# A change to a kernel

A Trainium2 kernel in raw Bass. Each change is traced through the code before it is run; then its result is given, and at the end why.

## The inputs

From the reference program:

~~~python
kernel_name = 'mk_gnn_resnorm_d1_gnn_r32_035ac2'
_drawn_inputs = setup_inputs
def setup_inputs(seed: int=0):
    np.random.seed(seed)
    _w = jnp.asarray
    def _rec_inputs():
        import jax
        import jax.numpy as jnp
        _gk = jax.random.key(seed)
        x = -0.000202 + 1 * jax.random.normal(jax.random.fold_in(_gk, 1), (50000, 128), jnp.float32)
        src = jax.random.randint(jax.random.fold_in(_gk, 2), (25000,), 0, 50000, jnp.int32)
        dst = jax.random.randint(jax.random.fold_in(_gk, 3), (25000,), 0, 50000, jnp.int32)
        _o = jnp.argsort(dst, stable=True)
        src = src[_o]
        dst = dst[_o]
        edge_weight = jax.random.uniform(jax.random.fold_in(_gk, 12), (25000,), jnp.float32, 0.0, 0.999998)
        return (x, src, dst, edge_weight)
    x, src, dst, edge_weight = _rec_inputs()
    def _L0_gnn_setup():
        import jax, jax.numpy as jnp
        import numpy as np
        N, E, H = (50000, 25000, 128)
        LN_EPS = 1e-05
        def layer_norm(x, gamma, beta):
            mu = jnp.mean(x, axis=-1, keepdims=True)
            var = jnp.mean((x - mu) ** 2, axis=-1, keepdims=True)
            return (x - mu) * jax.lax.rsqrt(var + LN_EPS) * gamma + beta
        key = jax.random.key(seed)
        ks = jax.random.split(key, 8)
        sc = 1.0 / np.sqrt(2 * H)
        return {'x': jax.random.normal(ks[0], (N, H), dtype=jnp.float32), 'edge_index': jax.random.randint(ks[1], (2, E), 0, N, dtype=jnp.int64), 'edge_weights': jax.random.uniform(ks[2], (E,), dtype=jnp.float32), 'msg_w': jax.random.normal(ks[3], (2 * H, H), dtype=jnp.float32) * sc, 'msg_b': jnp.zeros((H,), jnp.float32), 'msg_g': jnp.ones((H,), jnp.float32), 'msg_beta': jnp.zeros((H,), jnp.float32), 'upd_w': jax.random.normal(ks[4], (2 * H, H), dtype=jnp.float32) * sc, 'upd_b': jnp.zeros((H,), jnp.float32), 'upd_g': jnp.ones((H,), jnp.float32), 'upd_beta': jnp.zeros((H,), jnp.float32), 'gate_w': jax.random.normal(ks[5], (H, 1), dtype=jnp.float32) / np.sqrt(H), 'gate_b': jnp.zeros((1,), jnp.float32)}
    _L0_gnn_all = _L0_gnn_setup()
    _L0_gnn_in = {k: v for k, v in _L0_gnn_all.items() if k in ('msg_w', 'msg_b', 'msg_g', 'msg_beta', 'upd_w', 'upd_b', 'upd_g', 'upd_beta', 'gate_w', 'gate_b')}
    del _L0_gnn_all
    return {'x': x, 'src': src, 'dst': dst, 'edge_weight': edge_weight, 'L0_gnn_msg_w': _L0_gnn_in['msg_w'], 'L0_gnn_msg_b': _L0_gnn_in['msg_b'], 'L0_gnn_msg_g': _L0_gnn_in['msg_g'], 'L0_gnn_msg_beta': _L0_gnn_in['msg_beta'], 'L0_gnn_upd_w': _L0_gnn_in['upd_w'], 'L0_gnn_upd_b': _L0_gnn_in['upd_b'], 'L0_gnn_upd_g': _L0_gnn_in['upd_g'], 'L0_gnn_upd_beta': _L0_gnn_in['upd_beta'], 'L0_gnn_gate_w': _L0_gnn_in['gate_w'], 'L0_gnn_gate_b': _L0_gnn_in['gate_b']}
def setup_inputs(seed=0):
    import zlib
    import numpy as np
    out = dict(_drawn_inputs(seed))
    spreads = {'L0_gnn_msg_b': (0.0, 0.8),
     'L0_gnn_msg_g': (1.0, 0.6),
     'L0_gnn_msg_beta': (0.0, 0.8),
     'L0_gnn_upd_b': (0.0, 0.1),
     'L0_gnn_upd_g': (1.0, 0.2),
     'L0_gnn_upd_beta': (0.0, 0.298)}
    factors = {}
    for name, (base, spread) in spreads.items():
        noise = np.random.default_rng([zlib.crc32(name.encode()), seed]).standard_normal(out[name].shape)
        drawn = base * np.exp(spread * noise) if base else spread * noise
        out[name] = jnp.asarray(drawn.astype(out[name].dtype))
    for name, factor in factors.items():
        out[name] = (out[name] * factor).astype(out[name].dtype)
    return out
~~~

## The kernel

This version passes the check below. Parts that the changes do not touch are left out, as marked.

~~~python
from contextlib import ExitStack
import concourse.bass as bass
import numpy as np
from concourse import mybir
ALU = mybir.AluOpType
ACT = mybir.ActivationFunctionType
AX = mybir.AxisListType
F32 = mybir.dt.float32
I32 = mybir.dt.int32
BF16 = mybir.dt.bfloat16
P = 128
T = 4
LN_EPS = 1e-05
COUNT_EPS = 1e-08
REACH = 9
HALF = P // 2
SPAN = (T - 1) * HALF + P
FAR = float(1 << 20)
# ... lines 19 to 21 left out
HEAD = 2
SLOTS = 4
ROW = P + 1
def tiles(ap):
    return ap.rearrange("p (t h) -> p t h", h=P)
class Step:
    def __init__(self, c, m=None, unroll=1):
        self.c, self.m, self.unroll = c, m, unroll
    def back(self, n):
        return Step(self.c - n, self.m, self.unroll)
    def over(self, n):
        return Step(self.c // n, self.m, self.unroll // n if self.m is not None else 1)
    def at(self, a=1, b=0):
        return a * self.c + b if self.m is None else self.m * (a * self.unroll) + (a * self.c + b)
    def inside(self, low, high):
        return self.m is not None or low <= self.c < high
# ... lines 38 to 40 left out
def gnn_kernel(nc, x, src, dst, edge_weight, msg_w, msg_b, msg_g, msg_beta,
               upd_w, upd_b, upd_g, upd_beta, gate_w, gate_b, consts, out):
    N, H = x.shape
    E, = src.shape
    ET = -(-E // P)
# ... lines 46 to 49 left out
    NK = NB // 2
    assert NB == 2 * NK and NK == EG and EG % 2 == 1
    WT = NB * T
# ... lines 53 to 57 left out
    C_IDENT, C_IOTA, C_PLACE, C_BOUND, C_BOUNDC, C_TBASE, C_BASE, C_PART, C_LIMIT, C_WIN, C_END = const_columns(WT)
    with ExitStack() as ctx:
        def sb(name, shape, dt=F32):
            return ctx.enter_context(nc.sbuf_tensor(name, shape, dt))
        def psum(name):
            return ctx.enter_context(nc.psum_tensor(name, [P, 512], F32))
        def sem(name):
            return ctx.enter_context(nc.semaphore(name))
        rows_dram = nc.dram_tensor("rows_scratch", [MSG0 + NB * BN, ROW], F32, kind="Internal").ap()
        const_in = sb("const_in", [P, C_END])
        ident = const_in[:, C_IDENT:C_IDENT + P]
# ... lines 69 to 73 left out
        weights = sb("weights", [P, 4, P])
# ... lines 75 to 78 left out
        gate_bias = sb("gate_bias", [P, 1])
# ... lines 80 to 95 left out
        window = [sb(f"window{s}", [P, T * ROW]) for s in range(4)]
# ... lines 97 to 123 left out
        def sel_out(n):
            return (ps_h, ps_x, ps_t)[n // 3][:, n % 3 * ROW:(n % 3 + 1) * ROW]
        def u_tile(j, n):
            return ps_u[:, (j // 2) * 512 + (j % 2) * ROW:][:, 0:n]
        u_by_bank = ps_u[:].rearrange("p (a c) -> p a c", a=2)[:, :, 0:2 * ROW].rearrange(
            "p a (t h) -> p a t h", h=ROW)
        u_gates = u_by_bank[:, :, :, P:ROW]
        w_mean = sb("w_mean", [P, 4])
        bias_in = sb("bias_in", [P, 2, P])
        bias_mean = sb("bias_mean", [P, 2])
        upd_bias = sb("upd_bias", [P, P])
# ... lines 135 to 137 left out
        gate_b_in = sb("gate_b_in", [P, 1])
        halo_i = sb("halo_i", [P, 2, P + 2 * REACH], I32)
        halo = sb("halo", [P, 2, P + 2 * REACH])
        next_i = sb("next_i", [P, 2], I32)
        first_next = sb("first_next", [P, 2])
        first = sb("first", [P, 2])
        src_i = sb("src_i", [P, 2, P], I32)
        src_f = sb("src_f", [P, 2, P])
# ... lines 146 to 153 stand in the diff
        odd_sum = sb("odd_sum", [P, 1])
        sel = sb("sel", [P, 2, 2 * T * P])
        sel_rhs = sb("sel_rhs", [P, 2, ROW])
        fine = sb("fine", [P, 2 * T])
        fine_out = sb("fine_out", [P, 2 * T, P])
        starts = sb("starts", [P, 2 * T])
        ends = sb("ends", [P, T])
        block_start = sb("block_start", [P, 1])
# ... lines 162 to 172 stand in the diff
        block_starts_ready, starts_T, starts_ready = sem("block_starts_ready"), sem("starts_T"), sem("starts_ready")
        pads_stored = sem("pads_stored")
        met, weight_T, zeros_ready, sum_chain = sem("met"), sem("weight_T"), sem("zeros_ready"), sem("sum_chain")
        general_copied, slot_seen = sem("general_copied"), sem("slot_seen")
        general_gathered = [[sem(f"general_{side}{s}") for s in range(2)] for side in ("src", "dst")]
        group_loaded, group_hot, group_summed = sem("group_loaded"), sem("group_hot"), sem("group_summed")
        block_summed, sums_read, sums_ready, sums_stored = (
            sem("block_summed"), sem("sums_read"), sem("sums_ready"), sem("sums_stored"))
        walk_sems = []
        def walk_sem(name):
            walk_sems.append(sem(name))
            return walk_sems[-1]
        gathered = [[sem(f"gathered_{side}{s}") for s in range(SLOTS)] for side in ("src", "dst")]
# ... lines 186 to 206 left out
        def wait(eng, semaphore, value):
            if not (isinstance(value, int) and value <= 0):
                eng.wait_ge(semaphore, value)
        def walk(eng, step, last_lag, unroll=2):
            count = (NK - 1 - last_lag - 2) // unroll
# ... lines 212 to 214 left out
            with eng.Fori(0, count) as m:
                for c in range(start, start + unroll):
                    step(Step(c, m, unroll))
            for c in range(NK - 1, NK + last_lag):
                step(Step(c))
        def edge(task, at, lag):
            g = at.back(lag)
            if g.inside(HEAD, EG):
                task(g)
        def node(task, at, lag, b):
            k = at.back(lag)
            if k.inside(0, NK):
                task(k, b)
        def all_edges(eng, task):
            for g in range(3):
                task(Step(g))
            with eng.Fori(0, (EG - 3) // 2) as m:
                for c in range(3, 5):
                    task(Step(c, m, 2))
        def meet(eng, n):
            eng.drain().then_inc(met, 1)
            eng.wait_ge(met, 5 * n)
            eng.drain()
        def restart(eng, n):
            meet(eng, 2 * n - 1)
            if eng is nc.sync:
                for s in walk_sems:
                    eng.sem_clear(s)
            meet(eng, 2 * n)
# ... lines 244 to 267 stand in the diff
                             (next_i[full - 1:full, 1:2], row(dst, (ET - 1) * P, 1)),
                             (halo_i[1:P, 0, 0:REACH], before[0:P - 1]),
                             (halo_i[0:full, 1, 0:REACH], before[P - 1:]),
                             (halo_i[full:full + 1, 1, 0:REACH], row(dst, (ET - 1) * P - REACH, REACH)),
                             (halo_i[:, 0, REACH + P:], after[0:P]),
# ... lines 273 to 280 stand in the diff
            sp.wait_ge(pads_stored, 16 * len(pads))
            def block_rows(t, q, half=None):
                first_row = LAST if isinstance(q, int) and q == NB - 1 else q * BN
                if half is None:
                    return t[bass.ds(first_row, BN), :].rearrange("(j p) h -> p j h", p=P)
                return t[bass.ds(first_row + half * (BN // 2), BN // 2), :].rearrange("(j p) h -> p j h", p=P)
            def load_x(k, b):
                slot = 2 * (k.c % 2) + b
                wait(sp, y_ready, k.at(2, b - 3))
# ... lines 290 to 292 left out
            def pair_ready(k):
                wait(sp, u_done, k.at(4, -4))
# ... lines 295 to 297 left out
                else:
                    later = k.back(-1)
                    sp.wait_ge(rows_stored[later.c % 2], later.over(2).at(16, 16))
            def load_window(k, b, at):
                slot = 2 * (k.c % 2) + b
                for i in range(2):
                    sp.dma_start(window[slot][FIXED:P, :].rearrange("p (a i h) -> p i a h", i=2, h=ROW)[:, i],
                                 rows_dram[bass.ds(at + i * HALF, 2 * P), :].rearrange(
                                     "(a p) h -> p a h", p=P)[0:P - FIXED]).then_inc(win_loaded[slot], 16)
            def load_node_rows(k, b):
                slot = 2 * (k.c % 2) + b
                for i in range(2):
                    sp.dma_start(window[slot][:].rearrange("p (i a h) -> p i a h", i=2, h=ROW)[:, i],
# ... lines 311 to 317 left out
            def store_rows(g):
                sp.wait_ge(rows_ready, g.at(1, 1))
                sp.dma_start(rows_dram[bass.ds(g.at(BN, EDGE0), BN), :].rearrange("(j p) h -> p j h", p=P),
                             msg_rows[g.c % 2][:].rearrange("p (j h) -> p j h", h=ROW)).then_inc(
                                 rows_stored[g.c % 2], 16)
            def step(at, by_window=True):
                node(load_x, at, 2, 1)
                node(store_out, at, 4, 0)
                edge(store_rows, at, 0)
# ... lines 327 to 339 left out
            def sum_by_node():
# ... lines 341 to 345 left out
                with sp.Fori(0, NB) as q:
                    with sp.Fori(0, EG) as g:
                        sp.wait_ge(group_summed, q * EG + g + 1)
                        sp.dma_start(window[0][:].rearrange("p (j h) -> p j h", h=ROW),
                                     rows_dram[bass.ds(g * BN + EDGE0, BN), :].rearrange(
                                         "(j p) h -> p j h", p=P)).then_inc(group_loaded, 16)
                    sp.wait_ge(sums_ready, q + 1)
# ... lines 353 to 372 stand in the diff
                sp.wait_ge(rows_stored[s], 16 * ((EG + 1 - s) // 2))
        @block.gpsimd
        def _(pool):
            def gather_rows(rows, j, offsets):
                return nc.gpsimd.indirect_dma_start(rows[:, j * P:(j + 1) * P], None, x,
                                                    bass.IndirectOffsetOnAxis(ap=offsets, axis=0))
            def gather(g):
                s = g % SLOTS
                for side, read in enumerate((src_in, dst_in)):
                    wait(pool, read, g - SLOTS + 1)
                    for j in range(side * T, (side + 1) * T):
                        gather_rows(pair_rows[s], j, gather_idx[:, g, j:j + 1]).then_inc(gathered[side][s], 16)
            def gather_again(g):
                s = g.c % 2
                wait(pool, src_in, g.at(1, -1))
                wait(pool, dst_in, g.at(1, -1))
# ... lines 389 to 398 left out
            with is_general(pool):
                for side in range(2):
                    for s in range(SLOTS):
                        pool.wait_ge(gathered[side][s], 16 * T)
                restart(pool, 1)
                all_edges(pool, gather_again)
                restart(pool, 2)
            for g in range(SLOTS, EG):
                gather(g)
# ... lines 408 to 423 stand in the diff
                nc.scalar.copy(xsT[g.c % 2][:], ps_xs[:]).then_inc(xsT_ready, 1)
            def xdT_of(g):
                act.wait_ge(dst_in, g.at(1, 1))
                wait(act, z_done, g.at(1, -1))
                nc.scalar.copy(xdT[g.c % 2][:], ps_xd[:]).then_inc(xdT_ready, 1)
# ... lines 429 to 440 left out
            def emT_of(g):
                act.wait_ge(zn_back, g.at(1, 1))
                wait(act, mup_done, g.at(1, -1))
                nc.scalar.activation(emT[g.c % 2][:], ps_xs[:], ACT.Relu, bias=columns[:, 1:2],
                                     scale=columns[:, 0:1]).then_inc(emT_ready, 1)
            def xT_of(k, b):
                act.wait_ge(x_in, k.at(2, b + 1))
                wait(act, u_done, k.at(4, 2 * b - 2))
                nc.scalar.copy(xT[b][:], ps_x[:]).then_inc(xT_ready, 1)
# ... lines 450 to 460 left out
            def gates(k, b):
                act.wait_ge(u_done, k.at(4, 2 * b + 2))
                if k.m is None:
                    wait(act, gate_chain, k.at(4, 2 * b - 3))
                nc.scalar.activation(gate_exp[b][:].rearrange("p (a t) -> p a t", a=2).unsqueeze(3), u_gates,
                                     ACT.Exp, bias=gate_bias[:], scale=-1.0).then_inc(gate_exp_ready, 1)
# ... lines 467 to 473 left out
            def u_norm(k, b, a):
                if a == 0:
                    act.wait_ge(u_rstd_ready, k.at(2, b + 1))
                    wait(act, un_in, k.at(2, b - 1))
# ... lines 478 to 485 left out
            def hT_of(k, b):
                act.wait_ge(un_in, k.at(2, b + 1))
                wait(act, h_back, k.at(2, b - 1))
# ... lines 489 to 492 left out
                nc.scalar.activation(y_ln[b][:], y_small[b][:, 4], ACT.Ln, bias=LN_EPS / 4,
                                     scale=1.0 / P).then_inc(y_ln_ready, 1)
# ... lines 495 to 510 stand in the diff
                node(first_norms, at, 4, 1)
                node(other_norms, at, 4, 1)
# ... lines 513 to 533 left out
                edge(emT_of, at, 0)
                node(u_ln_of, at, 3, 1)
                node(gates, at, 3, 1)
# ... lines 537 to 549 stand in the diff
            def tile(t, j):
                return t[:, j * P:(j + 1) * P]
            def table_transposes(i, table, ps):
                pe.wait_ge(table_in, i + 1)
# ... lines 554 to 560 stand in the diff
            pe.wait_ge(sel_ready, 1)
            for n in range(2 * T):
                for c in range(2):
# ... lines 564 to 566 left out
            pe.wait_ge(params_ready, 1)
            def mean_weights():
                table_transposes(3, mean_weight, ps_u[:, 256:512])
            def general_and_starts():
# ... lines 571 to 573 left out
                nc.tensor.transpose(ps_t[0:1, 0:P], block_start[:], ident).then_inc(starts_T, 1)
            def bias(bank, rows):
                nc.tensor.matmul(bank, ones_bf[:], rows[:].rearrange("p t h -> p (t h)"),
                                 start=True, stop=False, skip_group_check=True)
            def pair_side(g, side, bank, rows, landed):
                s = g.c % len(rows)
                pe.wait_ge(landed[side][s], g.over(len(rows)).at(16 * T, 16 * T))
                for j in range(T):
                    last = nc.tensor.transpose(tile(bank, j), tile(rows[s], side * T + j), ident)
                return last
            def src_transposes(g, rows=pair_rows, landed=gathered):
                wait(pe, emT_ready, g.at())
                pair_side(g, 0, ps_xs, rows, landed).then_inc(src_in, 1)
            def dst_transposes(g, rows=pair_rows, landed=gathered):
                wait(pe, xdT_ready, g.at())
                pair_side(g, 1, ps_xd, rows, landed).then_inc(dst_in, 1)
            def message(g):
                pe.wait_ge(xsT_ready, g.at(1, 1))
                pe.wait_ge(xdT_ready, g.at(1, 1))
                wait(pe, rows_ready, g.at())
                bias(ps_z[:], msg_bias)
                for j in range(T):
                    nc.tensor.matmul(tile(ps_z, j), tile(xsT[g.c % 2], j), w_src, start=False, stop=False,
                                     skip_group_check=True)
                    last = nc.tensor.matmul(tile(ps_z, j), tile(xdT[g.c % 2], j), w_dst, start=False, stop=True,
                                            skip_group_check=True)
                last.then_inc(z_done, 1)
            def message_transposes(g):
                pe.wait_ge(zn_ready, g.at(1, 1))
                for j in range(T):
                    last = nc.tensor.transpose(tile(ps_xs, j), tile(zn[g.c % 2], j), ident)
                last.then_inc(zn_back, 1)
            def message_update(g):
                pe.wait_ge(emT_ready, g.at(1, 1))
                for j in range(T):
                    last = nc.tensor.matmul(tile(ps_z, j), tile(emT[g.c % 2], j), u_msg, start=True, stop=True)
                last.then_inc(mup_done, 1)
            def x_transposes(k, b):
                slot = 2 * (k.c % 2) + b
                pe.wait_ge(x_loaded[slot], k.over(2).at(16, 16))
                wait(pe, xT_ready, k.at(2, b))
# ... lines 615 to 617 left out
            def update(k, b, a):
# ... lines 619 to 622 left out
                wait(pe, un_ready, k.at(4, 2 * b - 1 + a))
# ... lines 624 to 634 left out
            def update_transposes(k, b):
                pe.wait_ge(un_ready, k.at(4, 2 * b + 2))
                wait(pe, hT_ready, k.at(2, b))
                for j in range(T):
                    last = nc.tensor.transpose(tile(ps_t, j), tile(un[b], j), ident)
                last.then_inc(un_in, 1)
            def back_transposes(k, b):
                pe.wait_ge(hT_ready, k.at(2, b + 1))
                wait(pe, y_ready, k.at(2, b))
                for j in range(T):
                    last = nc.tensor.transpose(tile(ps_h, j), tile(hT[b], j), ident)
                last.then_inc(h_back, 1)
            def general_edge(g):
                src_transposes(g, general_rows, general_gathered)
                dst_transposes(g, general_rows, general_gathered)
                message(g)
                message_transposes(g)
                message_update(g)
            def head(between=()):
                g = Step(0)
                src_transposes(g)
                dst_transposes(g)
                message(g)
                for task in between[0:1]:
                    task()
                message_transposes(g)
                message_update(g)
                dst_transposes(Step(1))
# ... lines 663 to 676 stand in the diff
                edge(message_update, at, 1)
                edge(src_transposes, at, 0)
                node(first_update, at, 3, 0)
# ... lines 680 to 682 left out
                edge(message, at, 0)
# ... lines 684 to 688 left out
                edge(message_transposes, at, 0)
            def sum_by_node():
                banks = (ps_t[:], xT[0][:]), (ps_x[:, 0:T], xT[0][:, 0:T])
                with pe.Fori(0, NB) as q:
# ... lines 693 to 695 left out
                    with pe.Fori(0, EG) as g:
                        pe.wait_ge(group_hot, q * EG + g + 1)
                        for i in range(T):
                            for j in range(T):
                                nc.tensor.matmul(tile(ps_t, j), tile(sum_hot[i], j),
                                                 window[0][:, i * ROW:i * ROW + P],
# ... lines 702 to 704 left out
                        last.then_inc(group_summed, 1)
                    for bank, zeros in banks:
                        last = nc.tensor.matmul(bank, ones[:], zeros, start=False, stop=True, skip_group_check=True)
# ... lines 708 to 713 stand in the diff
                last.then_inc(weight_T, 1)
                all_edges(pe, general_edge)
                pe.wait_ge(zeros_ready, 1)
# ... lines 717 to 722 stand in the diff
            links = [0]
            def link(instruction):
                links[0] += 1
# ... lines 726 to 741 stand in the diff
            for s in range(4):
                v.memset(window[s][0:1, :].rearrange("p (j h) -> p j h", h=ROW)[:, :, P:ROW], ALWAYS)
            dve.wait_ge(pads_ready, 4)
            dve.wait_ge(keys_loaded, 16 * 6)
            here = halo[:, :, REACH:REACH + P]
            v.tensor_copy(src_f[:], src_i[:]).then_inc(table_in, 1)
            link(v.tensor_copy(here, halo_i[:, :, REACH:REACH + P]))
            v.scalar_tensor_tensor(dst_idx_f[:], here, FAR, here, ALU.is_lt, ALU.mult).then_inc(table_in, 1)
            v.tensor_copy(first[:], halo[:, :, REACH:REACH + 1].rearrange("p c a -> p (c a)")).then_inc(table_in, 1)
            for i in range(2):
                dve.wait_ge(table_T, i + 1)
# ... lines 753 to 770 stand in the diff
            for i in range(3):
# ... lines 772 to 777 stand in the diff
                link(v.scalar_tensor_tensor(bias_sum[:, i], bias_part[:, i], mask[i], bias_sum[:, i - 1],
                                            ALU.mult, ALU.add))
            v.tensor_copy(msg_bias[:], bias_sum[:, 2].unsqueeze(1).to_broadcast([P, T, P])).then_inc(params_ready, 1)
            dve.wait_ge(edges_loaded, 16 * 12)
            v.tensor_copy(first_next[:], next_i[:])
            v.tensor_copy(sel_rhs[:, :, 0:P], here)
            v.tensor_copy(sel_rhs[:, :, P:ROW], const_in[:, C_TBASE:C_TBASE + 2].unsqueeze(2))
            link(v.memset(first[0:1, 0:1], -1.0))
            bound = const_in[:, C_BOUND:C_BOUND + 2 * T * P]
            for c in range(2):
                last = v.tensor_scalar(sel[:, c], bound, first_next[:, c:c + 1], None, ALU.is_le)
            link(last)
            for c in range(2):
                last = v.scalar_tensor_tensor(sel[:, c], bound, first[:, c:c + 1], sel[:, c], ALU.is_gt, ALU.mult)
# ... lines 792 to 816 stand in the diff
                v.tensor_tensor(odd[:, 0], here, halo[:, :, REACH + 1:REACH + 1 + P], ALU.is_gt)
                link(v.tensor_tensor(odd[:, 1], here, halo[:, :, 2 * REACH:2 * REACH + P], ALU.is_equal))
                v.memset(odd[:, 2], 0.0)
                link(v.scalar_tensor_tensor(odd[:, 1], here, FAR, odd[:, 1], ALU.is_lt, ALU.mult))
                dve.wait_ge(sel_done, 1)
                for n in range(2 * T):
                    last = v.tensor_scalar(fine_out[:, n], sel_out(n)[:, 0:P],
# ... lines 824 to 829 stand in the diff
                steps = const_in[:, C_WIN:C_WIN + T]
                v.tensor_tensor(ends[:], starts[:, T:2 * T], steps, ALU.subtract)
                link(v.tensor_tensor(starts[:, 0:T], starts[:, 0:T], steps, ALU.subtract))
                link(v.tensor_reduce(block_start[:], starts[:, 0:T], AX.X, ALU.min))
                link(v.tensor_scalar(ends[:], ends[:], float(P - FIXED), block_start[:], ALU.subtract, ALU.is_gt))
                v.tensor_copy(odd[0:NB, 2, 0, 0:T], ends[0:NB])
                link(v.tensor_tensor(odd[0:NB, 2, 1, 0:1], block_start[0:NB], const_in[0:NB, C_LIMIT:C_LIMIT + 1],
                                     ALU.is_gt))
                v.tensor_reduce(odd_sum[:], odd[:].rearrange("p a b c -> p (a b c)"), AX.X, ALU.add).then_inc(
                    odd_ready, 1)
                v.tensor_scalar(block_start[:], block_start[:], float(EDGE0), None, ALU.add).then_inc(
                    block_starts_ready, 1)
            def general_and_starts():
                dve.wait_ge(odd_done, 1)
                link(v.tensor_scalar(general[:], ps_u[:, 1023:1024], 1.0, None, ALU.min))
# ... lines 845 to 847 left out
            def by_row(column):
                return column.unsqueeze(2).to_broadcast([P, T, P])
            def z_norm(g):
                dve.wait_ge(z_rstd_ready, g.at(1, 1))
                wait(dve, zn_back, g.at(1, -1))
                v.tensor_tensor(tiles(zn[g.c % 2][:]), tiles(ps_z[:]), by_row(z_rstd[:]), ALU.mult).then_inc(
                    zn_ready, 1)
            def rows(g):
                dve.wait_ge(mup_done, g.at(1, 1))
                wait(dve, rows_stored[g.c % 2], g.over(2).at(16))
                r = msg_rows[g.c % 2][:].rearrange("p (j h) -> p j h", h=ROW)
                v.tensor_tensor(r[:, :, 0:P], tiles(ps_z[:]), by_row(weight_col[:, bass.ds(g.at(T), T)]), ALU.mult)
                v.tensor_copy(r[:, :, P:ROW], dst_col[:, bass.ds(g.at(T), T)].unsqueeze(2)).then_inc(rows_ready, 1)
            def one_hots(k, b):
                slot = 2 * (k.c % 2) + b
                dve.wait_ge(win_loaded[slot], k.over(2).at(32, 32))
                wait(dve, u_done, k.at(4, 2 * b - 2))
                w = window[slot][:].rearrange("p (j h) -> p j h", h=ROW)
                v.scalar_tensor_tensor(tiles(onehot[b][:]), w[:, :, P:ROW].to_broadcast([P, T, P]),
                                       block_base[:, bass.ds(k.at(2, b), 1)], tiles(iota_block),
                                       ALU.subtract, ALU.is_equal).then_inc(hot_ready, 1)
            def residual(k, b):
                gates = gate_small[b]
                dve.wait_ge(gate_chain, k.at(4, 2 * b + 2))
                v.scalar_tensor_tensor(gates[:, 2], gates[:, 1], 2.0, gates[:, 1], ALU.add, ALU.mult).then_inc(
# ... lines 873 to 884 left out
            def small_sums(y_block, gate_block):
                if gate_block is not None:
                    n, c = gate_block
                    dve.wait_ge(gate_exp_ready, n.at(2, c + 1))
                    v.tensor_scalar(gate_small[c][:, 0], gate_exp[c][:], 2.0, 1.0, ALU.mult, ALU.add).then_inc(
                        gate_chain, 1)
                if y_block is not None:
# ... lines 892 to 895 left out
                    v.scalar_tensor_tensor(small[:, 1], gate_small[b][:, 2], P * LN_EPS / 4, stats[:, :, 2],
                                           ALU.mult, ALU.add).then_inc(y_chain, 1)
# ... lines 898 to 900 left out
                if y_block is not None:
                    dve.wait_ge(y_chain, k.at(8, 4 * b + 3))
                    v.scalar_tensor_tensor(small[:, 2], small[:, 0], P / 4.0, small[:, 0], ALU.mult, ALU.mult)
                    v.tensor_tensor(small[:, 3], small[:, 1], stats[:, :, 5], ALU.add).then_inc(y_chain, 1)
                    v.scalar_tensor_tensor(small[:, 5], small[:, 0], -0.5, stats[:, :, 1],
                                           ALU.mult, ALU.add).then_inc(y_mean_ready, 1)
                    dve.wait_ge(y_chain, k.at(8, 4 * b + 4))
                    v.tensor_tensor(small[:, 4], small[:, 2], small[:, 3], ALU.add).then_inc(y_var_ready, 1)
# ... lines 909 to 913 left out
            def result(k, b):
                dve.wait_ge(y_rstd_ready, k.at(2, b + 1))
                dve.wait_ge(y_mean_ready, k.at(2, b + 1))
                wait(dve, out_stored[b], k.at(16))
                for j in range(T):
                    cols = slice(j * P, (j + 1) * P)
                    last = v.tensor_scalar(out_rows[b][:, cols], y[b][:, cols], y_small[b][:, 5, j:j + 1],
                                           y_rstd[b][:, j:j + 1], ALU.subtract, ALU.mult)
                last.then_inc(out_ready, 1)
            def whole_edge(g):
                z_norm(g)
                rows(g)
            def head(between=()):
                z_norm(Step(0))
# ... lines 928 to 937 stand in the diff
                node(result, at, 4, 0)
                node(y_halves, at, 4, 1)
                node(one_hots, at, 2, 0)
                edge(rows, at, 0)
# ... lines 942 to 947 left out
            def sum_by_node():
                v.memset(xT[0][:], 0.0).then_inc(zeros_ready, 1)
                for j in range(T):
                    last = v.tensor_scalar(iota_block[0:1, j * P:(j + 1) * P], iota_row[0:1, :], float(j * P), None,
                                           ALU.add)
                link(last)
                for j in range(T):
                    v.tensor_scalar(block_nodes[:, j * P:(j + 1) * P], iota_row, float(j * P), None, ALU.add)
                    last = v.tensor_scalar(node_col[:, j:j + 1], const_in[:, C_TBASE:C_TBASE + 1], 1.0 / P,
                                           float(j * P), ALU.mult, ALU.add)
                last.then_inc(sum_chain, 1)
                with dve.Fori(0, NB) as q:
                    with dve.Fori(0, EG) as g:
                        dve.wait_ge(sum_chain, 5 * q + 1)
                        dve.wait_ge(group_loaded, q * (16 * EG) + g * 16 + 16)
                        for i in range(T):
                            last = v.tensor_scalar(sum_hot[i][:], block_nodes[:],
                                                   window[0][:, i * ROW + P:(i + 1) * ROW], None, ALU.is_equal)
# ... lines 966 to 968 left out
                    v.tensor_scalar(node_recip[:, 0], ps_x[:, 0:T], COUNT_EPS, None, ALU.add).then_inc(sum_chain, 1)
# ... lines 970 to 972 left out
                    v.scalar_tensor_tensor(node_recip[:, 2], ps_x[:, 0:T], 0.0, node_recip[:, 1],
                                           ALU.is_gt, ALU.mult).then_inc(sum_chain, 1)
                    dve.wait_ge(sum_chain, 5 * q + 4)
                    r = msg_rows[0][:].rearrange("p (j h) -> p j h", h=ROW)
                    v.tensor_tensor(r[:, :, 0:P], tiles(ps_t[:]), by_row(node_recip[:, 2]), ALU.mult).then_inc(
                        sums_read, 1)
                    dve.wait_ge(sums_read, q + 2)
                    v.tensor_tensor(r[:, :, 0:P], r[:, :, 0:P], upd_bias[:].unsqueeze(1).to_broadcast([P, T, P]),
                                    ALU.add)
                    v.tensor_copy(r[:, :, P:ROW], node_col[:].unsqueeze(2)).then_inc(sums_ready, 1)
# ... lines 983 to 990 stand in the diff
                all_edges(dve, whole_edge)
# ... lines 992 to 997 stand in the diff
    wt = blocks * T
    at = const_columns(wt)
    c = np.zeros((P, at[-1]), np.float32)
    rows = np.arange(P, dtype=np.float32)
# ... lines 1002 to 1011 left out
    c[:, at[1]:at[2]] = rows[None, :]
# ... lines 1013 to 1015 left out
    c[:, at[5]] = rows * P
    c[:, at[5] + 1] = (rows + P) * P
# ... lines 1018 to 1022 left out
_INS = ["x", "src", "dst", "edge_weight", "L0_gnn_msg_w", "L0_gnn_msg_b", "L0_gnn_msg_g", "L0_gnn_msg_beta",
# ... lines 1024 to 1038 left out
~~~

## The check

Each version is built for the chip and then run in the instruction-level simulator with its race detector on. The run must end, and the outputs must be finite and agree with the reference within bounds. A version can fail by a data race, a semaphore race, a deadlock, NaN or inf, wrong values, a read of memory that it has not written, or a refusal by the build. The simulator fills memory that was never written with NaN and refuses most reads of bytes that still belong to an earlier tile. The race detector takes semaphore waits and drains, with what follows from them, as order. Queue order serves between TensorE's matmuls and transposes, except in the row-tile case below; on another engine it does not order a compute instruction's write after an earlier compute instruction's read, whatever the distance. It also counts as data races, when nothing orders them, two engines on one PSUM bank and 32-partition quadrant, reads included; two matmuls from different row tiles of one tiling mode into one bank and quadrant; and two Pool instructions in which different Q7 cores both read or both write the same 16 partitions, the cores being counted from each operand's start partition. A wait on an engine's compute instruction covers its earlier compute instructions. Most reads of SBUF or PSUM bytes last written under another tensor's name are refused, padding included.

## Change 1, to the kernel above

~~~diff
--- before.py
+++ after.py
@@ -146,8 +146,8 @@
         dst_idx_f = sb("dst_idx_f", [P, 2, P])
         weight_f = sb("weight_f", [P, 2, P])
         mean_weight = sb("mean_weight", [P, 2, P])
-        same = [sb(f"same{s}", [P, 2, P + REACH], BF16) for s in range(3)]
-        count_side = [sb(f"count_side{s}", [P, 2, P], BF16) for s in range(2)]
+        equal = sb("equal", [P, 2, P + 2 * REACH - 1])
+        count_side = [sb(f"count_side{s}", [P, 2, P + REACH - 1]) for s in range(2)]
         count = sb("count", [P, 2, P])
         recip = sb("recip", [P, 2, P])
         odd = sb("odd", [P, 3, 2, P])
@@ -162,11 +162,12 @@
         general = sb("general", [P, 1])
         general_i = sb("general_i", [P, 1], I32)
         pad_rows = sb("pad_rows", [P, ROW])
-        loaded, edges_loaded, consts_loaded = sem("loaded"), sem("edges_loaded"), sem("consts_loaded")
+        ident_loaded, tables_loaded, places_loaded = sem("ident_loaded"), sem("tables_loaded"), sem("places_loaded")
+        loaded, edges_loaded, weights_loaded = sem("loaded"), sem("edges_loaded"), sem("weights_loaded")
         pads_ready = sem("pads_ready")
         table_in, table_T = sem("table_in"), sem("table_T")
         keys_loaded = sem("keys_loaded")
-        setup_chain, count_chain = sem("setup_chain"), sem("count_chain")
+        setup_chain = sem("setup_chain")
         sel_ready, sel_done = sem("sel_ready"), sem("sel_done")
         odd_ready, odd_done = sem("odd_ready"), sem("odd_done")
         idx_ready, params_ready = sem("idx_ready"), sem("params_ready")
@@ -244,24 +245,25 @@
         def is_general(eng):
             eng.wait_ge(starts_ready, 1)
             return eng.If(eng.value_load(general_i[0:1, 0:1], min_val=0, max_val=1) > 0)
+        def row(v, a, n):
+            return v[a:a + n].rearrange("(a q) -> a q", a=1)
+        def spread(eng, v, buffer, semaphore):
+            full, over = ET - P - 1, E - (ET - 1) * P
+            v2 = v[0:(ET - 1) * P].rearrange("(t q) -> t q", q=P)
+            eng.dma_start(buffer[:, 0, :], v2[0:P]).then_inc(semaphore, 16)
+            eng.dma_start(buffer[0:full, 1, :], v2[P:]).then_inc(semaphore, 16)
+            eng.dma_start(buffer[full:full + 1, 1, 0:over], row(v, (ET - 1) * P, over)).then_inc(semaphore, 16)
         block = ctx.enter_context(nc.Block())
         @block.sync
         def _(sp):
-            full, over = ET - P - 1, E - (ET - 1) * P
+            full = ET - P - 1
             by_tile = dst[0:(ET - 1) * P].rearrange("(t q) -> t q", q=P)
             before = dst[P - REACH:P - REACH + (ET - 2) * P].rearrange("(t q) -> t q", q=P)[:, 0:REACH]
             after = dst[P:(ET - 1) * P].rearrange("(t q) -> t q", q=P)[:, 0:REACH]
-            def row(v, a, n):
-                return v[a:a + n].rearrange("(a q) -> a q", a=1)
-            def spread(v, buffer, semaphore):
-                v2 = v[0:(ET - 1) * P].rearrange("(t q) -> t q", q=P)
-                sp.dma_start(buffer[:, 0, :], v2[0:P]).then_inc(semaphore, 16)
-                sp.dma_start(buffer[0:full, 1, :], v2[P:]).then_inc(semaphore, 16)
-                sp.dma_start(buffer[full:full + 1, 1, 0:over], row(v, (ET - 1) * P, over)).then_inc(semaphore, 16)
-            sp.dma_start(const_in[:], consts).then_inc(consts_loaded, 16)
+            sp.dma_start(ident, consts[:, C_IDENT:C_IDENT + P]).then_inc(ident_loaded, 16)
+            sp.wait_ge(pads_ready, 1)
+            spread(sp, src, src_i, keys_loaded)
             sp.wait_ge(pads_ready, 4)
-            spread(src, src_i, keys_loaded)
-            spread(dst, halo_i[:, :, REACH:REACH + P], keys_loaded)
             with nc.allow_non_contiguous_dma(reason="a word for each tile"):
                 for a, b in ((next_i[:, 0:1], after[0:P, 0:1]),
                              (next_i[0:full - 1, 1:2], after[P:, 0:1]),
@@ -273,8 +275,8 @@
                              (halo_i[0:full - 1, 1, REACH + P:], after[P:]),
                              (halo_i[full - 1:full, 1, REACH + P:], row(dst, (ET - 1) * P, REACH))):
                     sp.dma_start(a, b).then_inc(edges_loaded, 16)
-            spread(edge_weight, weight_f, edges_loaded)
-            sp.wait_ge(params_ready, 1)
+            spread(sp, edge_weight, weight_f, edges_loaded)
+            sp.dma_start(const_in[:, C_IOTA:C_BOUND], consts[:, C_IOTA:C_BOUND]).then_inc(places_loaded, 16)
             pads = [*range(0, EDGE0, P), *range(PAD0, MSG0, P)]
             for a in pads:
                 sp.dma_start(rows_dram[a:a + P, :], pad_rows[:]).then_inc(pads_stored, 16)
@@ -353,20 +355,20 @@
                     sp.dma_start(rows_dram[bass.ds(q * BN + MSG0, BN), :].rearrange("(j p) h -> p j h", p=P),
                                  msg_rows[0][:].rearrange("p (j h) -> p j h", h=ROW)).then_inc(sums_stored, 16)
                 sp.wait_ge(sums_stored, 16 * (NB + 1))
-            def head():
-                for g in range(HEAD):
-                    store_rows(Step(g))
-            head()
+            store_rows(Step(0))
             with is_general(sp):
+                store_rows(Step(1))
                 for s in range(2):
                     sp.wait_ge(rows_stored[s], 16)
                 restart(sp, 1)
                 all_edges(sp, store_rows)
                 sum_by_node()
                 restart(sp, 2)
-                head()
+                store_rows(Step(0))
+                store_rows(Step(1))
                 walk(sp, lambda at: step(at, by_window=False), 4)
             with sp.Else():
+                store_rows(Step(1))
                 walk(sp, step, 4)
             for s in range(2):
                 sp.wait_ge(out_stored[s], 16 * NK)
@@ -408,16 +410,19 @@
         @block.scalar
         def _(act):
             with nc.allow_non_contiguous_dma(reason="vectors of 128 as columns"):
-                act.dma_start(weights[:, 0:2], msg_w.rearrange("(a k) h -> k a h", a=2)).then_inc(loaded, 16)
-                act.dma_start(weights[:, 2:4], upd_w.rearrange("(a k) h -> k a h", a=2)).then_inc(loaded, 16)
+                act.wait_ge(pads_ready, 2)
+                spread(act, dst, halo_i[:, :, REACH:REACH + P], keys_loaded)
+                act.dma_start(weights[:, 0:2], msg_w.rearrange("(a k) h -> k a h", a=2)).then_inc(weights_loaded, 16)
+                act.dma_start(weights[:, 2:4], upd_w.rearrange("(a k) h -> k a h", a=2)).then_inc(weights_loaded, 16)
+                for i, v in enumerate((msg_b, upd_b)):
+                    act.dma_start(bias_in[:, i, :], v.rearrange("(a h) -> a h", a=1).to_broadcast([P, P])).then_inc(
+                        weights_loaded, 16)
+                act.dma_start(const_in[:, C_BOUND:C_END], consts[:, C_BOUND:C_END]).then_inc(tables_loaded, 16)
                 act.dma_start(u_x_gate[:, P:ROW], gate_w).then_inc(loaded, 16)
                 for i, v in enumerate((msg_g, msg_beta, upd_g, upd_beta)):
                     act.dma_start(columns[:, i:i + 1], v.rearrange("(h a) -> h a", a=1)).then_inc(loaded, 16)
                 act.dma_start(gate_b_in[:],
                               gate_b.rearrange("(h a) -> h a", a=1).to_broadcast([P, 1])).then_inc(loaded, 16)
-                for i, v in enumerate((msg_b, upd_b)):
-                    act.dma_start(bias_in[:, i, :], v.rearrange("(a h) -> a h", a=1).to_broadcast([P, P])).then_inc(
-                        loaded, 16)
             def xsT_of(g):
                 act.wait_ge(src_in, g.at(1, 1))
                 wait(act, z_done, g.at(1, -1))
@@ -495,16 +500,18 @@
             def y_rstd_of(k, b):
                 act.wait_ge(y_ln_ready, k.at(2, b + 1))
                 nc.scalar.activation(y_rstd[b][:], y_ln[b][:], ACT.Exp, scale=-0.5).then_inc(y_rstd_ready, 1)
-            def whole_edge(g):
+            def to_rstd(g):
                 xsT_of(g)
                 xdT_of(g)
                 z_squares(g)
                 z_ln_of(g)
                 z_rstd_of(g)
+            def whole_edge(g):
+                to_rstd(g)
                 emT_of(g)
             def head():
-                for g in range(HEAD):
-                    whole_edge(Step(g))
+                whole_edge(Step(0))
+                to_rstd(Step(1))
             def step(at):
                 node(u_rstd_of, at, 4, 1)
                 node(xT_of, at, 3, 0)
@@ -537,13 +544,19 @@
             act.add_instruction(mybir.InstLoadActFuncSet(
                 name=nc.get_next_instruction_name(), engine=mybir.EngineType.Activation,
                 act_func_set_id=LN_EXP_SET))
-            act.wait_ge(loaded, 16 * 10)
+            act.wait_ge(loaded, 16 * 6)
+            act.wait_ge(params_ready, 1)
+            for s in range(4):
+                nc.scalar.copy(window[s][0:1, :].rearrange("p (j h) -> p j h", h=ROW)[:, :, 0:P],
+                               upd_bias[0:1].unsqueeze(1).to_broadcast([1, T, P]))
             head()
             with is_general(act):
+                emT_of(Step(1))
                 restart(act, 1)
                 all_edges(act, whole_edge)
                 restart(act, 2)
                 head()
+            emT_of(Step(1))
             walk(act, step, 5)
         @block.tensor
         def _(pe):
@@ -554,7 +567,7 @@
                 for c in range(2):
                     last = nc.tensor.transpose(ps[:, c * P:(c + 1) * P], table[:, c, :], ident)
                 last.then_inc(table_T, 1)
-            pe.wait_ge(consts_loaded, 16)
+            pe.wait_ge(ident_loaded, 16)
             for i, (table, ps) in enumerate(((src_f, ps_t[:, 0:256]), (dst_idx_f, ps_u[:, 512:768]),
                                              (halo[:, :, REACH:REACH + P], ps_u[:, 0:256]))):
                 table_transposes(i, table, ps)
@@ -663,14 +676,10 @@
                 src_transposes(Step(1))
                 for task in between[1:2]:
                     task()
-                for n in range(1, HEAD):
-                    g = Step(n)
-                    if n > 1:
-                        src_transposes(g)
-                        dst_transposes(g)
-                    message(g)
-                    message_transposes(g)
-                    message_update(g)
+                message(Step(1))
+            def rest_of_head():
+                message_transposes(Step(1))
+                message_update(Step(1))
             def step(at):
                 node(back_transposes, at, 4, 0)
                 edge(dst_transposes, at, 0)
@@ -708,6 +717,7 @@
                     last.then_inc(block_summed, 1)
             head((mean_weights, general_and_starts))
             with is_general(pe):
+                rest_of_head()
                 restart(pe, 1)
                 for c in range(2):
                     last = nc.tensor.transpose(ps_u[:, c * P:(c + 1) * P], weight_f[:, c, :], ident)
@@ -717,6 +727,7 @@
                 sum_by_node()
                 restart(pe, 2)
                 head()
+            rest_of_head()
             walk(pe, step, 4, unroll=SLOTS)
         @block.vector
         def _(dve):
@@ -726,16 +737,14 @@
                 instruction.then_inc(setup_chain, 1)
                 dve.wait_ge(setup_chain, links[0])
             v = nc.vector
+            v.memset(src_i[:], 0).then_inc(pads_ready, 1)
             v.memset(halo_i[:], int(FAR)).then_inc(pads_ready, 1)
             v.memset(next_i[:], int(FAR)).then_inc(pads_ready, 1)
-            v.memset(src_i[:], 0).then_inc(pads_ready, 1)
             v.memset(weight_f[:], 0.0).then_inc(pads_ready, 1)
             v.memset(ones[:], 1.0)
             v.memset(ones_bf[:], 1.0)
             v.memset(pad_rows[:, 0:P], 0.0)
             v.memset(pad_rows[:, P:ROW], FAR)
-            v.memset(count_side[0][:], 1.0)
-            v.memset(count_side[1][:], 0.0)
             for s in range(4):
                 last = v.memset(window[s][0:FIXED, :], 0.0)
             link(last)
@@ -753,18 +762,13 @@
                 v.tensor_copy(gather_idx[:, :, i * T:(i + 1) * T],
                               (ps_t[:, 0:ET], ps_u[:, 512:512 + ET])[i].rearrange("p (g t) -> p g t", t=T)).then_inc(
                                   idx_ready, 1)
-            dve.wait_ge(loaded, 16 * 10)
-            dve.wait_ge(consts_loaded, 16)
+            dve.wait_ge(weights_loaded, 16 * 4)
             v.tensor_reduce(bias_mean[:], bias_in[:], AX.X, ALU.add)
             link(v.tensor_reduce(w_mean[:], weights[:], AX.X, ALU.add))
             v.tensor_scalar(bias_mean[:], bias_mean[:], -1.0 / P, None, ALU.mult)
             link(v.tensor_scalar(w_mean[:], w_mean[:], -1.0 / P, None, ALU.mult))
-            v.tensor_scalar(gate_bias[:], gate_b_in[:], -1.0, None, ALU.mult)
             v.tensor_scalar(bias_left[:, 0], bias_in[:, 0], bias_mean[:, 0:1], None, ALU.add)
             link(v.tensor_scalar(upd_bias[:], bias_in[:, 1], bias_mean[:, 1:2], None, ALU.add))
-            for s in range(4):
-                v.tensor_copy(window[s][0:1, :].rearrange("p (j h) -> p j h", h=ROW)[:, :, 0:P],
-                              upd_bias[0:1].unsqueeze(1).to_broadcast([1, T, P]))
             for i, centred in enumerate((w_src, w_dst, u_x_gate[:, 0:P], u_msg)):
                 last = v.tensor_scalar(centred, weights[:, i], w_mean[:, i:i + 1], None, ALU.add)
             link(last)
@@ -772,6 +776,7 @@
                 link(v.tensor_copy(bias_part[:, i], bias_left[:, i]))
                 if i < 2:
                     link(v.tensor_tensor(bias_left[:, i + 1], bias_left[:, i], bias_part[:, i], ALU.subtract))
+            dve.wait_ge(tables_loaded, 16)
             mask = [const_in[:, C_PART + i:C_PART + i + 1] for i in range(3)]
             link(v.tensor_scalar(bias_sum[:, 0], bias_part[:, 0], mask[0], None, ALU.mult))
             for i in (1, 2):
@@ -792,25 +797,25 @@
             last.then_inc(sel_ready, 1)
             v.tensor_copy(halo[:, :, 0:REACH], halo_i[:, :, 0:REACH])
             link(v.tensor_copy(halo[:, :, REACH + P:], halo_i[:, :, REACH + P:]))
-            def equal(d):
-                return v.tensor_tensor(same[d % 3][:, :, 0:P + d], halo[:, :, REACH - d:REACH + P],
-                                       halo[:, :, REACH:REACH + P + d], ALU.is_equal).then_inc(count_chain, 1)
-            equal(1)
-            for d in range(1, REACH + 1):
-                if d < REACH:
-                    wait(dve, count_chain, 3 * d - 3)
-                    equal(d + 1)
-                for side, at in enumerate((d, 0)):
-                    dve.wait_ge(count_chain, max(1, 3 * d - 3 + side))
-                    v.tensor_tensor(count_side[side][:], count_side[side][:], same[d % 3][:, :, at:at + P],
-                                    ALU.add).then_inc(count_chain, 1)
-            dve.wait_ge(count_chain, 3 * REACH)
-            link(v.tensor_tensor(count[:], count_side[0][:], count_side[1][:], ALU.add))
+            link(v.tensor_tensor(equal[:], halo[:, :, 0:P + 2 * REACH - 1], halo[:, :, 1:P + 2 * REACH],
+                                 ALU.is_equal))
+            for c in range(2):
+                before = equal[:, c, 0:REACH + P - 1]
+                behind = equal[:, c, REACH:P + 2 * REACH - 1][:, ::-1]
+                v.tensor_tensor_scan(count_side[0][:, c, 0:REACH + P - 1], before, before, 0.0, ALU.mult, ALU.add)
+                last = v.tensor_tensor_scan(count_side[1][:, c, 0:P + REACH - 1][:, ::-1], behind, behind, 0.0,
+                                            ALU.mult, ALU.add)
+            link(last)
+            link(v.scalar_tensor_tensor(count[:], count_side[0][:, :, REACH - 1:REACH - 1 + P], 1.0,
+                                        count_side[1][:, :, 0:P], ALU.add, ALU.add))
             link(v.tensor_scalar(recip[:], count[:], COUNT_EPS, None, ALU.add))
             link(v.reciprocal(recip[:], recip[:]))
             link(v.scalar_tensor_tensor(recip[:], count[:], 0.0, recip[:], ALU.is_gt, ALU.mult))
             v.tensor_tensor(mean_weight[:], weight_f[:], recip[:], ALU.mult).then_inc(table_in, 1)
             def windows():
+                dve.wait_ge(loaded, 16 * 6)
+                v.tensor_scalar(gate_bias[:], gate_b_in[:], -1.0, None, ALU.mult)
+                dve.wait_ge(places_loaded, 16)
                 dve.wait_ge(table_T, 4)
                 v.tensor_copy(dst_col[:], ps_u[:, 0:ET])
                 link(v.tensor_copy(weight_col[:], ps_u[:, 256:256 + ET]))
@@ -824,6 +829,7 @@
                                            const_in[:, C_BOUNDC + n:C_BOUNDC + n + 1], None, ALU.is_lt, ALU.add,
                                            accum_out=fine[:, n:n + 1])
                 link(last)
+            def block_starts():
                 for n in range(2 * T):
                     last = v.tensor_tensor(starts[:, n:n + 1], sel_out(n)[:, P:ROW], fine[:, n:n + 1], ALU.add)
                 link(last)
@@ -928,10 +934,9 @@
                 for task in between[0:1]:
                     task()
                 rows(Step(0))
-                for task in between[1:2]:
+                for task in between[1:]:
                     task()
-                for g in range(1, HEAD):
-                    whole_edge(Step(g))
+                z_norm(Step(1))
             def step(at):
                 node(residual, at, 4, 1)
                 edge(z_norm, at, 0)
@@ -983,8 +988,9 @@
                     v.tensor_scalar(block_nodes[:], block_nodes[:], float(BN), None, ALU.add).then_inc(sum_chain, 1)
                     dve.wait_ge(sums_ready, q + 1)
                     v.tensor_scalar(node_col[:], node_col[:], float(BN), None, ALU.add).then_inc(sum_chain, 1)
-            head((windows, general_and_starts))
+            head((windows, block_starts, general_and_starts))
             with is_general(dve):
+                rows(Step(1))
                 restart(dve, 1)
                 dve.wait_ge(weight_T, 1)
                 link(v.tensor_copy(weight_col[:], ps_u[:, 0:ET]))
@@ -992,6 +998,7 @@
                 sum_by_node()
                 restart(dve, 2)
                 head()
+            rows(Step(1))
             walk(dve, step, 4)
 def constants(n_nodes):
     blocks = -(-n_nodes // (T * P))
~~~

### Trace

**Step 1. Hunks, in order.**
- Buffers: `same` leaves; `equal` [P,2,145] enters; `count_side` becomes fp32 [P,2,136].
- Semaphores: `consts_loaded` splits into `ident_loaded`, `tables_loaded`, `places_loaded`; `weights_loaded` is new; `count_chain` leaves.
- `row` and `spread` move out; `spread` takes an engine.
- sync start: ident DMA, `pads_ready` 1, src; dst moves to scalar. Later the `C_IOTA:C_BOUND` DMA is added, and `sp.wait_ge(params_ready, 1)` before the pad stores is removed.
- sync head: `store_rows(Step(1))` moves behind `is_general`.
- scalar DMAs: dst behind `pads_ready` 2; four on `weights_loaded`, one on `tables_loaded`, six on `loaded`.
- scalar compute: `to_rstd`; window row 0 copies move here; `emT_of(Step(1))` is delayed.
- PE: waits `ident_loaded`; `rest_of_head`.
- vector: memset order, scan-based counts, moved waits, `block_starts` split, `rows(Step(1))` delayed.

**Step 2. Key loads.** The DVE memsets `src_i` (`pads_ready` 1), `halo_i` (2), `next_i` (3), `weight_f` (4). SP loads `src_i` after 1, and ACT loads the `halo_i` centre after 2. SP writes the halo edges, `next_i` and `weight_f` after 4. The edge columns 0:9 and 137: are disjoint from ACT's 9:137. `keys_loaded` receives 3 + 3 DMAs, and `dve.wait_ge(keys_loaded, 16 * 6)` takes the full 96. The Trainium skill says only a full count means that all data has landed, and this is one.

**Step 3. Constants.** PE needs only the identity, covered by `ident_loaded`. The mask (`C_PART`), `C_BOUND`, `C_TBASE`, `C_BOUNDC`, `C_WIN` and `C_LIMIT` lie at or above `C_BOUND`, and the first such read follows `dve.wait_ge(tables_loaded, 16)`. The slices for `iota_row` and `iota_block` are left out; their printed readers, `one_hots` and `sum_by_node`, come after `dve.wait_ge(places_loaded, 16)` in `windows`. No early reader is visible.

**Step 4. Parameter waits.** `weights_loaded` gets two weights plus two biases, 64, equal to the wait. `loaded` gets 1 + 4 + 1 = 6 DMAs, 96, equal to both waits. `gate_bias` now forms in `windows` after that wait. Its reader `gates` runs in the walk, behind `starts_ready`, which follows the DVE's later work on `general`. `u_x_gate[:, P:ROW]` is likewise read by PE in `update`, past the same branch.

**Step 5. Pad stores.** What stands between the DVE's writes of `pad_rows` and SP's reads? The DVE order is:
- `v.memset(weight_f[:], 0.0).then_inc(pads_ready, 1)`, the fourth increment;
- `v.memset(ones[:], 1.0)`, `v.memset(ones_bf[:], 1.0)`;
- `v.memset(pad_rows[:, 0:P], 0.0)`, `v.memset(pad_rows[:, P:ROW], FAR)`, neither with an increment;
- the window memsets, whose last is linked to `setup_chain`.

SP's order is `sp.wait_ge(pads_ready, 4)`, the edge DMAs, `spread(sp, edge_weight, ...)`, the `places_loaded` DMA, then `sp.dma_start(rows_dram[a:a + P, :], pad_rows[:])`. The diff prints the lines from the last edge DMA to the first pad store without a gap.

`pads_ready` 4 covers the DVE only up to the `weight_f` memset. The two `pad_rows` memsets come later. Before the change, `params_ready` was raised by the `msg_bias` copy, long after them, so SP's wait covered them. That wait is gone, and SP has no other wait on the DVE before the stores: `sp.wait_ge(pads_stored, ...)` comes after them and counts the stores themselves. The dozen or so DMAs issued first take time but create no order. The Trainium skill's overview describes engines as independent processors that are ordered only through semaphores. These accesses are therefore unordered: a DVE write and a DMA read of `pad_rows`, all 129 columns.

**Step 6. Does the read also find NaN?** The DVE needs only four short memsets after the fourth increment, while SP issues more than ten DMAs. The data very likely is present, so neither an unwritten read nor wrong values is the natural first symptom. The race remains.

**Step 7. Window row 0.** ACT waits `params_ready` 1, which covers `upd_bias` (linked) and the earlier window memsets. It writes columns 0:P of each slot row; the DVE's `ALWAYS` goes to P:ROW. SP's `load_window` starts at partition `FIXED`. PE consumes ACT's later `xsT_ready`, which covers the copies. In the general path `load_node_rows` follows `restart`. These accesses are ordered.

**Step 8. Counts by scan.** `equal[i]` compares halo i with i+1. The scan gives s = e·s + e, the length of the preceding run. Position p reads index 8+p, at most 135 of 136. The reversed scan covers `equal[9:145]`, 136 long, and position p gives the following run. Their sum plus 1 is the group size. Example: a group of 3 at its middle gives 1 + 1 + 1 = 3. Groups that reach nine ahead set `odd[:, 1]` and go general. Pads form long runs but carry weight 0 and finite reciprocals. Both scan inputs start at partition 0, so no quadrant mismatch arises. The page says nothing on a reversed output; 1-D unit negative steps fit the step field.

**Step 9. Head split.** PE does `message(Step(1))` after `rows_ready` 1, supplied by `rows(Step(0))` before `block_starts`. ACT's `to_rstd(Step(1))` needs `z_done` 2 and serves `z_norm(Step(1))`. After the branch PE's `rest_of_head`, ACT's `emT_of` and DVE's `rows` supply one another. In the general arm each of these three engines finishes edge 1 before `restart`, then repeats its head. Counts balance and no cycle shows. `block_starts` reads the selection banks before `block_starts_ready`; the PE wait in front of the `ps_t` transpose is in left-out lines.

**Step 10. Weighing.** The counts, split loads and head rearrangement close on printed lines. The removed `params_ready` wait leaves the `pad_rows` memsets and pad-store DMAs without any order on every schedule. The forecast is a data race on `pad_rows`, ahead of any numerical effect.

Verdict before the run: it fails with a data race (chance of passing: 5 in 100).

### Result

The version failed with a data race.

~~~text
RaceCondition: Single-core race (core 0)
READ(pad_rows) without proper synchronization with prior op WRITE(pad_rows) which is DVE instruction #7, but this READ is only synchronized with DVE instructions through #4. The current op is SDMA packets on HWDGE queue of SP (qSPDynamicHW) engines 0,1,2,3,4,5,6,7,8,9,10,11,12,13,14,15 (#17 on engine 0).
Prior Instruction I-5425 : DVE Memset out=[dt.float32@pad_rows_set:[[129, 128], [1, 128]]] mode=Const constant=0 
Current Instruction I-71 :  SP DMACopy out=[dt.float32@rows_scratch_set:[[129, 128], [1, 129]]] in=[dt.float32@pad_rows_set:[[129, 128], [1, 129]]] queue=qSPDynamicHW mode=Copy oob_is_err=True cce_op=AluOpType.bypass single_packet=False ant_dge_precooked=True  update:S[pads_stored]+=16
~~~

## Trying a fix

Step 5 found it: the read, I-71, is the SP pad store; the write, DVE #7 (I-5425), is the `pad_rows[:, 0:P]` memset; #4 is the `weight_f` memset behind `pads_ready` 4. Both `pad_rows` memsets must precede that increment; moving them adds no semaphore count.

~~~diff
--- before.py
+++ after.py
@@ -741,9 +741,9 @@
             v.memset(halo_i[:], int(FAR)).then_inc(pads_ready, 1)
             v.memset(next_i[:], int(FAR)).then_inc(pads_ready, 1)
+            v.memset(pad_rows[:, 0:P], 0.0)
+            v.memset(pad_rows[:, P:ROW], FAR)
             v.memset(weight_f[:], 0.0).then_inc(pads_ready, 1)
             v.memset(ones[:], 1.0)
             v.memset(ones_bf[:], 1.0)
-            v.memset(pad_rows[:, 0:P], 0.0)
-            v.memset(pad_rows[:, P:ROW], FAR)
             for s in range(4):
                 last = v.memset(window[s][0:FIXED, :], 0.0)
~~~

With the two memsets as DVE instructions 4 and 5 and `weight_f` as 6, `sp.wait_ge(pads_ready, 4)` covers both before any pad store. No count or buffer size changes, and the early waits for 1 and 2 keep their meaning. The remaining risk is a second fault hidden so far, in the reversed scans, the split head or left-out lines; the printed orders close, so a pass is likely. Chance of passing: 86 in 100.

The patched version passed the check.

The pass confirms that ordering both memsets ahead of `pads_ready` 4 cures the race; the patched version was not run on a chip. "must precede that increment" is too strong: an increment on the `FAR` memset and an SP wait for 5 before the stores would also serve. The patch orders slightly more than the race needs: SP's edge and `weight_f` loads now wait for both `pad_rows` memsets, which they do not need.

## Why change 1 failed

By the check's rules a wait on an engine's compute instruction covers its earlier compute instructions, not its later ones. Before the change, `sp.wait_ge(params_ready, 1)` protected the pad stores. The Trainium skill's big-picture page agrees that engines synchronize only through semaphores and that unsynced access to the same memory is a real hazard. A chip could therefore store stale pad rows; the DMAs issued in between do not forbid it, since they order nothing against the DVE.

The trace in hindsight. The forecast before the first run was right, and step 5 decided it. Step 6's counts hold: 13 DMAs (9 edge, 3 weight, 1 places) lie between SP's wait and the stores, and four DVE memsets follow the fourth increment up to and including the `FAR` memset.

Step 6's guess that the data is normally present was not run on its own. Step 3 on `iota_row` and `iota_block`, and step 9 on the `ps_t` transpose, rested on left-out lines. Step 10's sentence that the split loads and the head rearrangement close on printed lines was therefore too strong. The patched version's pass settles for the simulator, on these inputs and the arm that they took, the doubts about the reversed scans, the counts and the split head.

To carry over. When a change removes or moves a wait on one engine, list every buffer that the following instructions and DMAs read or write, and find each conflicting earlier access against the increments that the remaining waits count. Off TensorE, an engine's access placed after those increments is ordered only if another wait or a drain, with what follows from them, covers it.
